# A change to a kernel

A Trainium2 kernel in raw Bass. Each change is traced through the code before it is run; then its result is given, and at the end why.

## The inputs

The reference program's inputs, by name, type and shape:

~~~text
x: float32 [3125, 128]
src: int32 [100000]
dst: int32 [100000]
L0_gnn_W1: float32 [128, 256]
L0_gnn_b1: float32 [256]
L0_gnn_W2: float32 [256, 128]
L0_gnn_b2: float32 [128]
L1_gnn_W1: float32 [128, 16]
L1_gnn_b1: float32 [16]
L1_gnn_W2: float32 [16, 128]
L1_gnn_b2: float32 [128]
L2_gnn_W: float32 [128, 128]
L2_gnn_att_src: float32 [4, 32]
L2_gnn_att_dst: float32 [4, 32]
L2_gnn_bias: float32 [128]
L2_gnn_W_res: float32 [128, 128]
L2_gnn_bn_gamma: float32 [128]
L2_gnn_bn_beta: float32 [128]
L2_gnn_bn_mean: float32 [128]
L2_gnn_bn_var: float32 [128]
L3_gnn_Wn: float32 [128, 128]
L3_gnn_bn: float32 [128]
L3_gnn_WQ: float32 [4, 128, 128]
L3_gnn_bQ: float32 [4, 128]
L3_gnn_WK: float32 [4, 128, 128]
L3_gnn_bK: float32 [4, 128]
L3_gnn_WV: float32 [4, 128, 128]
L3_gnn_bV: float32 [4, 128]
L3_gnn_WO: float32 [4, 128, 128]
L3_gnn_bO: float32 [4, 128]
L3_gnn_ln_g: float32 [4, 128]
L3_gnn_ln_b: float32 [4, 128]
L3_gnn_Wout: float32 [128, 128]
L3_gnn_bout: float32 [128]
~~~

## The kernel

This version passes the check below. Parts that the changes do not touch are left out, as marked.

~~~python
from contextlib import ExitStack
import numpy as np
import concourse.bass as bass
from concourse import mybir
FP32, BF16, FP16, I32 = mybir.dt.float32, mybir.dt.bfloat16, mybir.dt.float16, mybir.dt.int32
FP32R = mybir.dt.float32r
ALU = mybir.AluOpType
ACT = mybir.ActivationFunctionType
AX = mybir.AxisListType
N, E, D = 3125, 100000, 128
T = 125
NT = N // T
C4 = 4 * T
NC = (NT + 3) // 4
FULL = NT - 3 * NC
CHUNKS = [(T * (3 * c + min(c, FULL)), T * (3 * c + 3 + min(c + 1, FULL))) for c in range(NC)]
NO_EDGE = -1.0e30
TINY = 2.0 ** -60
EP = 128
SPAN = 12 * EP
ROWS = (E + SPAN - 1) // SPAN
NG = ROWS * SPAN // EP
LAST = E - (ROWS - 1) * SPAN
CELL, PAIRS = 25, N // 25
# ... lines 25 to 30 left out
class Marks:
    def __init__(self, sem):
        self.sem, self.n = sem, 0
    def inc(self, ins, by=1):
        ins.then_inc(self.sem, by)
        self.n += by
        return self.n
def chain(eng, marks, ins):
    eng.wait_ge(marks.sem, marks.inc(ins))
WIDE = T - T % 16
LANDED = 32
def load_rows(eng, out, in_, landed):
    eng.dma_start(out[0:WIDE], in_[0:WIDE]).then_inc(landed, 16)
    eng.dma_start(out[WIDE:T], in_[WIDE:T]).then_inc(landed, 16)
def pairs_of_blocks(eng, step):
    with eng.Fori(0, NT // 2) as i:
        step(2 * i, 0, i)
        step(2 * i + 1, 1, i)
    step(NT - 1, 0, NT // 2)
class Norm:
    def __init__(self, sem, name, stat, x, h, spare, relu=True):
        self.scales_ready, self.scalar_done = sem(f"{name}_scales"), sem(f"{name}_scalar")
# ... lines 53 to 76 stand in the diff
        chain(dve, m, dve.tensor_tensor(half, half, half, ALU.mult))
        dve.tensor_scalar(mean, mean, 0.5, None, ALU.mult)
        chain(dve, m, dve.tensor_scalar(var, var, 1.0 / D, 1e-5, ALU.mult, ALU.add))
        dve.scalar_tensor_tensor(out=var, in0=half, scalar=0.25, in1=var, op0=ALU.mult, op1=ALU.add).then_inc(self.scales_ready, 1)
        dve.wait_ge(self.scalar_done, 1)
# ... lines 82 to 89 stand in the diff
            chain(dve, m, dve.tensor_scalar(rest, rest, 0.0, None, ALU.max))
        dve.wait_ge(self.scalar_done, 2)
def twice(pairs):
    return pairs[:, :, 1:2].bitcast(FP16)
def prepare(nc, G):
    with ExitStack() as ctx:
        sb = lambda name, shape, dt=FP32: ctx.enter_context(nc.sbuf_tensor(name, shape, dt))
        ps = lambda name, shape, dt=FP32: ctx.enter_context(nc.psum_tensor(name, shape, dt))
        sem = lambda name: ctx.enter_context(nc.semaphore(name))
# ... lines 99 to 104 left out
        rows = sb("rows", [PAIRS, 2, NG])
# ... lines 106 to 111 left out
        work = sb("ln_work", [T, NT, D])
        stat = sb("ln_stat", [T, 4, NT])
# ... lines 114 to 126 left out
        turned = sem("turned")
        x, h, ident, kp = G["x"], G["h"], G["ident"], G["kp"]
        norm = Norm(sem, "norm0", stat, x, h, work)
        bounds = (0, WIDTHS[0] - 1, WIDTHS[0], CELL - 1)
        with nc.Block() as block:
            @block.sync
            def _(sp):
                full = (ROWS - 1) * SPAN
# ... lines 135 to 172 left out
            def _(act):
                norm.scalar(act)
            @block.vector
            def _(dve):
# ... lines 177 to 206 left out
                for k in range(4):
                    j, column = k // 2, k % 2
# ... lines 209 to 230 left out
def build_counts(nc, G):
    SLOTS, RING = PAIRS // NT, 4
# ... lines 233 to 244 left out
    with ExitStack() as ctx:
        sb = lambda name, shape, dt=FP32: ctx.enter_context(nc.sbuf_tensor(name, shape, dt))
        ps = lambda name, shape, dt=FP32: ctx.enter_context(nc.psum_tensor(name, shape, dt))
        sem = lambda name: ctx.enter_context(nc.semaphore(name))
# ... lines 249 to 261 left out
        ranges, h, sums, ident, kp = G["ranges"], G["h"], G["agg"], G["ident"], G["kp"]
# ... lines 263 to 469 left out
        self.tiles, self.filled, self.read = tiles, filled, read
# ... lines 471 to 474 left out
    def fill(self, pe, name, i):
        q = self.first[name] + i
        before = q - len(self.tiles)
        if before >= 0:
            who = self.readers[before]
            pe.wait_ge(self.read[who], self.readers[:before + 1].count(who))
        return self.tiles[q % len(self.tiles)]
    def full(self, eng, name, i):
        q = self.first[name] + i
        eng.wait_ge(self.filled, q + 1)
        return self.tiles[q % len(self.tiles)]
    def done(self, eng, name, n=None):
        at = self.first[name]
        who = self.readers[at]
        n = n or next((k for k in range(at, len(self.readers) + 1)
                       if k in self.first.values() and k > at or k == len(self.readers))) - at
        eng.wait_ge(self.read[who], self.readers[:at + n].count(who))
def bank_set(nc, ctx, name, stages, count=4):
    tiles = [ctx.enter_context(nc.psum_tensor(f"{name}_bank{k}", [128, 512], FP32)) for k in range(count)]
    filled = ctx.enter_context(nc.semaphore(f"{name}_filled"))
    read = {who: ctx.enter_context(nc.semaphore(f"{name}_read_{who}")) for who in ("act", "dve")}
    return Banks(tiles, filled, read, stages)
def tiles_of(c):
    a, z = CHUNKS[c]
    return range(a // T, z // T)
def pe_turn(pe, banks, name, src, width, ident):
    for c in range(NC):
        bank = banks.fill(pe, name, c)
        for j, t in enumerate(tiles_of(c)):
            last = pe.transpose(bank[0:width, j * T:(j + 1) * T], src[:, t, 0:width], ident[0:T, 0:T])
        last.then_inc(banks.filled, 1)
def pe_columns(pe, banks, name, weight, src):
    for c, (a, z) in enumerate(CHUNKS):
        bank = banks.fill(pe, name, c)
        pe.matmul(bank[0:weight.shape[1], 0:z - a], weight, src[:, a:z], start=True, stop=True).then_inc(banks.filled, 1)
# ... lines 510 to 512 left out
        bank = banks.fill(pe, name, c)
# ... lines 514 to 518 left out
def act_columns(act, banks, name, out, rows=128, func=None, bias=None, scale=1.0):
    for c, (a, z) in enumerate(CHUNKS):
        bank = banks.full(act, name, c)
        if bias is None:
            last = act.activation(out[:, a:z], bank[0:rows, 0:z - a], func or ACT.Copy, scale=scale)
        else:
            last = act.activation(out[:, a:z], bank[0:rows, 0:z - a], func or ACT.Identity, bias=bias, scale=scale)
        last.then_inc(banks.read["act"], 1)
def rows_view(bank, c, width):
    n = len(tiles_of(c))
    return bank[0:T, 0:n * width].rearrange("p (t d) -> p t d", d=width)
def layers_0_1(nc, G):
    HID = 16
    SLOTS, EARLY = 9, 6
    with ExitStack() as ctx:
        sb = lambda name, shape, dt=FP32: ctx.enter_context(nc.sbuf_tensor(name, shape, dt))
        ps = lambda name, shape, dt=FP32: ctx.enter_context(nc.psum_tensor(name, shape, dt))
        sem = lambda name: ctx.enter_context(nc.semaphore(name))
        x, h, agg, ident = G["x"], G["h"], G["agg"], G["ident"]
        work = sb("work0", [T, NT, D])
        stat = sb("stat0", [T, 4, NT])
# ... lines 540 to 568 left out
        every = lambda v, n: v.unsqueeze(1).broadcast_to([T, NT, n])
        loads, groups, last_use = [], [], [0] * SLOTS
        held = {}
# ... lines 572 to 609 left out
                def _(pool):
                    pool.memset(u_wide[:, :, HID:], 0.0).then_inc(u_cleared, 1)
# ... lines 612 to 630 left out
                def _(act):
                    act.wait_ge(deg_ready, 1)
                    act.activation(G["dinv"][:, :], G["dinv"][:, :], ACT.Sqrt).then_inc(deg_root, 1)
                    act.wait_ge(weights_in, 16 * 8)
                    for j in range(2):
                        act_columns(act, banks, f"hid{j}", hid[j], func=ACT.Relu, bias=b1[:, j:j + 1])
                    norms[0].scalar(act)
                    act_columns(act, banks, "h1", cols)
# ... lines 639 to 667 left out
        with ExitStack() as convs:
            vcols = convs.enter_context(nc.sbuf_tensor("vcols", [128, N], FP32))
            counts += [convs.enter_context(nc.sbuf_tensor(f"counts{p}", [T, N], FP32)) for p in range(EARLY, SLOTS)]
            sum_ps = [convs.enter_context(nc.psum_tensor(f"conv_sum{c}", [128, C4], FP32)) for c in range(NC)]
            rows_ps = convs.enter_context(nc.psum_tensor("conv_rows", [T, NT * HID], FP32))
# ... lines 673 to 675 left out
                def _(sp):
                    for i in range(EARLY, len(loads)):
                        load(sp, i)
# ... lines 679 to 699 left out
                def _(act):
                    for r in range(2):
                        act.wait_ge(group_used, half_groups * (r + 1))
                        if r:
                            act.wait_ge(rows_turned, r)
                        for c, (a, z) in enumerate(CHUNKS):
                            act.activation(vcols[:, a:z], sum_ps[c][:, 0:z - a], ACT.Copy).then_inc(sum_copied, 1)
# ... lines 707 to 726 left out
                def _(pe):
                    pe_turn(pe, banks, "v", conv, HID, ident)
                    banks.done(pe, "v")
                    pe_rows(pe, banks, "y", [vcols], [cw2[:, :]])
                @block.scalar
                def _(act):
                    act_columns(act, banks, "v", vcols, rows=HID)
                    act.wait_ge(soft_in, 1)
                    act.activation(work[:, :, :], work[:, :, :], ACT.Exp).then_inc(soft_out, 1)
                    act.wait_ge(soft_in, 2)
                    act.activation(small[:, 1, :], small[:, 1, :], ACT.Ln).then_inc(soft_out, 1)
                    norms[1].scalar(act)
# ... lines 739 to 762 left out
        self.who = ["act" if c in by_act else "dve" for c in range(NC)]
    def credit(self, eng, who):
        eng.sem_inc(self.copied[who], self.who.count(who))
    def count(self, unit, c):
        who = self.who[c]
        return unit * self.who.count(who) + (self.who[:c + 1].count(who) + self.who.count(who))
# ... lines 769 to 785 left out
def graph_attention(nc, G):
    HEADS, CH, SLOPE, EPS = 4, 32, 0.2, 1e-5
    LN2 = float(np.log(2.0))
    PIECES = ((0, 8), (8, 16), (16, 24), (24, 25))
    NP, RING, LAG = len(PIECES), 3, 2
    UNITS, SET = HEADS * NT, 4
    with ExitStack() as ctx:
        sem = lambda name: ctx.enter_context(nc.semaphore(name))
        sbo = lambda name, shape, dt=FP32: ctx.enter_context(nc.sbuf_tensor(name, shape, dt))
        x, h, ident = G["x"], G["h"], G["ident"]
        res = sbo("res", [T, NT, D])
        vals = G["h_mem"][:, 0:NT * D].rearrange("p (t h w) -> p t h w", t=NT, h=HEADS)
# ... lines 798 to 801 left out
        neg = sbo("neg", [T, NT, HEADS])
# ... lines 803 to 835 left out
                def _(pool):
                    pool.memset(att[:, :], 0.0).then_inc(att_zero, 1)
# ... lines 838 to 855 left out
                def _(act):
                    act_columns(act, banks, "h", cols)
                    act_columns(act, banks, "vcols", vcols)
                    act.wait_ge(lines_ready, 2)
                    act.activation(lines_turned[:, :, :], lines_ps[:, :, :], ACT.Copy).then_inc(lines_copied, 1)
# ... lines 861 to 882 left out
        with ExitStack() as loop:
# ... lines 884 to 889 left out
            bank = [loop.enter_context(nc.psum_tensor(f"gturned{r}", [T, 2, 512], FP32)) for r in range(RING)]
# ... lines 891 to 899 left out
            exp_done = sem("gexp_done")
# ... lines 901 to 904 left out
            sum_ready = sem("gsum_ready")
# ... lines 906 to 910 left out
            with nc.Block() as block:
                @block.sync
                def _(sp):
                    def load_lines(half, g):
                        if half:
                            sp.wait_ge(logits_made, 2 * NT * half - 1 + g)
                        for j in range(2):
                            one = G["lines_dram"][j, :, :].rearrange("(h t) p -> h (t p)", h=HEADS)[2 * half + g:2 * half + g + 1, :]
# ... lines 919 to 932 left out
                def _(dve):
# ... lines 934 to 940 left out
                    def maximum(n):
# ... lines 942 to 945 left out
                        here = row[n % RING][:, :]
# ... lines 947 to 1035 left out
        with ExitStack() as post:
            sb = lambda name, shape, dt=FP32: post.enter_context(nc.sbuf_tensor(name, shape, dt))
            work = sb("work2", [T, NT, D])
            stat = sb("stat2", [T, 4, NT])
            total = sb("total", [T, NT, HEADS])
            rows = sb("rows2", [T, 5, D])
# ... lines 1042 to 1044 left out
            post_dve = sem("l2post_dve")
            norm = Norm(sem, "norm3", stat, x, h, work)
            own_in, own_out = sem("own_in"), sem("own_out")
            with nc.Block() as block:
                @block.sync
                def _(sp):
                    for k, name in enumerate(("bias", "bn_gamma", "bn_beta", "bn_mean", "bn_var")):
                        sp.dma_start(rows[:, k, :], G[f"L2_gnn_{name}"].unsqueeze(0).broadcast_to([T, D])).then_inc(rows_in, 16)
# ... lines 1053 to 1062 left out
                def _(dve):
                    m = Marks(post_dve)
                    every = lambda k: rows[:, k, :].unsqueeze(1).broadcast_to([T, NT, D])
# ... lines 1066 to 1079 left out
                    bias, gamma, beta, mean, root = (rows[:, k, :] for k in range(5))
# ... lines 1081 to 1088 left out
                    chain(dve, m, dve.tensor_scalar(res[:, :, :], work[:, :, :], 0.0, -1.0, ALU.max, ALU.add))
                    dve.tensor_scalar(work[:, :, :], work[:, :, :], 0.0, None, ALU.min).then_inc(elu_in, 1)
                    chain(dve, m, dve.tensor_tensor(x[:, :, :], x[:, :, :], res[:, :, :], ALU.add))
                    dve.wait_ge(elu_out, 1)
                    chain(dve, m, dve.tensor_tensor(x[:, :, :], x[:, :, :], work[:, :, :], ALU.add))
                    norm.vector(dve, m)
def transformer(nc, G):
# ... lines 1096 to 1101 stand in the diff
        msg = msg_mem[0:T, 0:NT * D].rearrange("p (t d) -> p t d", d=D)
# ... lines 1103 to 1216 stand in the diff
                    ps = lambda name, shape, dt=FP32: loop.enter_context(nc.psum_tensor(name, shape, dt))
                    def sem(name):
# ... lines 1219 to 1245 stand in the diff
                        to, q, c = (b + 1, 1 - p, c + AHEAD) if c + AHEAD < NC else (b + 2, p, c + AHEAD - NC)
                        if not (isinstance(to, int) and to >= NT):
                            act_on(to, q, c)
                    def over_blocks(eng, step):
                        with eng.Fori(0, NT // 2 - 1) as i:
                            step(2 * i, 0)
                            step(2 * i + 1, 1)
                        for b in range(NT - 3, NT):
                            step(b, b % 2)
# ... lines 1255 to 1266 stand in the diff
                                pool.tensor_copy(q_high[p][:, :], q[:, bass.ds(b * T, T)]).then_inc(q_staged, 1)
                                pool.wait_ge(q_staged, 2 * b + 1)
# ... lines 1269 to 1276 stand in the diff
                            def scores(b, p, c):
                                a, z = CHUNKS[c]
                                if c == 0:
                                    pe.wait_ge(q_staged, 2 * b + 2)
                                before = c - S_BANKS if c >= S_BANKS else max(k for k in range(NC) if k % S_BANKS == c) - NC
                                pe.wait_ge(scores_read, b * NC + (before + 1 + NC))
                                z += (z - a) % 2
# ... lines 1284 to 1287 left out
                                last.then_inc(scores_ready, 1)
                            def weigh(b, p, c):
                                if c == 0:
                                    pe.wait_ge(sum_read, b + 1)
                                turned.wait_copied(pe, b, c)
# ... lines 1293 to 1295 left out
                                if c == NC - 1:
                                    last.then_inc(sum_ready, 1)
                            def turn(b, p, c):
                                pe.wait_ge(exp_done, b * NC + (c + 1))
# ... lines 1300 to 1303 left out
                            def step(b, p):
                                for c in range(NC):
                                    ahead(b, p, c, scores)
                                    turn(b, p, c)
                                    if c:
                                        weigh(b, p, c - 1)
                                weigh(b, p, NC - 1)
# ... lines 1311 to 1316 left out
                        def _(act):
# ... lines 1318 to 1324 left out
                            def step(b, p):
# ... lines 1326 to 1337 left out
                        def _(dve):
# ... lines 1339 to 1341 left out
                            def maximum(b, p, c):
# ... lines 1343 to 1347 left out
                                dve.sem_inc(G["passed"], 1)
                                dve.tensor_tensor_reduce(out=row[p][:, a:z], in0=s_ps[c % S_BANKS][:, 0:z - a], in1=bias[p][0:T, a:z],
                                                         scale=1.0, scalar=-3.0e38, op0=ALU.add, op1=ALU.max,
                                                         accum_out=top[p][:, c:c + 1]).then_inc(scores_read, 1)
                                if c == NC - 1:
                                    dve.wait_ge(scores_read, b * NC + 2 * NC)
                                    dve.sem_inc(G["passed"], 1)
                                    dve.tensor_reduce(neg[p][:, :], top[p][:, :], AX.X, ALU.max, negate=True).then_inc(max_done, 1)
                            def finish(b, p):
                                dve.wait_ge(sum_ready, b + 1)
                                dve.reciprocal(inv[p][:, :], sum_ps[p][:, D:D + 1]).then_inc(inv_done, 1)
                                dve.wait_ge(inv_done, b + 1)
                                dve.tensor_scalar(msg[:, bass.ds(b, 1), :], sum_ps[p][:, 0:D].unsqueeze(1), inv[p][:, :],
                                                  G["has_in"][:, bass.ds(b, 1)], ALU.mult, ALU.mult).then_inc(sum_read, 1)
                            def step(b, p):
                                for c in range(NC):
                                    ahead(b, p, c, maximum)
                                    if c not in ACT_COPIES["attention"]:
                                        turned.copy(dve, "dve", b, c, bank[c % T_BANKS], wcol[c % T_BANKS])
                                finish(b, p)
                            for c in range(NC):
                                maximum(0, 0, c)
                            for c in range(AHEAD):
# ... lines 1371 to 1402 stand in the diff
                            for c in range(NC + 1):
                                if c < NC:
                                    ts = tiles_of(c)
                                    bank = banks.full(dve, "out", c)
                                    part = slice(ts[0], ts[-1] + 1)
                                    dve.tensor_tensor(work[:, part, :], rows_view(bank, c, D), h[:, part, :], ALU.add).then_inc(banks.read["dve"], 1)
# ... lines 1409 to 1425 stand in the diff
          "L2_gnn_W", "L2_gnn_att_src", "L2_gnn_att_dst", "L2_gnn_bias", "L2_gnn_W_res",
          "L2_gnn_bn_gamma", "L2_gnn_bn_beta", "L2_gnn_bn_mean", "L2_gnn_bn_var",
          "L3_gnn_Wn", "L3_gnn_bn", "L3_gnn_WQ", "L3_gnn_bQ", "L3_gnn_WK", "L3_gnn_bK",
          "L3_gnn_WV", "L3_gnn_bV", "L3_gnn_WO", "L3_gnn_bO", "L3_gnn_ln_g", "L3_gnn_ln_b",
          "L3_gnn_Wout", "L3_gnn_bout"]
def program(nc, ins, out):
    with ExitStack() as ctx:
        sb = lambda name, shape, dt=FP32: ctx.enter_context(nc.sbuf_tensor(name, shape, dt))
        dram = lambda name, shape, dt=FP32: nc.dram_tensor(name, shape, dt).ap()
        G = dict(ins)
# ... lines 1436 to 1442 left out
        G["ident"] = sb("ident", [128, 128])
        G["dinv"] = sb("dinv", [T, NT])
        G["has_in"] = sb("has_in", [T, NT])
        G["passed"] = ctx.enter_context(nc.semaphore("passed"))
# ... lines 1447 to 1475 left out
~~~

## The check

Each version is built for the chip and then run in the instruction-level simulator with its race detector on. The run must end, and the outputs must be finite and agree with the reference within bounds. A version can fail by a data race, a semaphore race, a deadlock, NaN or inf, wrong values, a read of memory that it has not written, or a refusal by the build. The simulator fills memory that was never written with NaN and refuses most reads of bytes that still belong to an earlier tile.

## Change 1, to the kernel above

~~~diff
--- before.py
+++ after.py
@@ -53,24 +53,9 @@
         self.sems = [self.scales_ready, self.scalar_done]
         self.stat, self.x, self.h, self.parts, self.relu = stat, x, h, spare[:, :, 0:6], relu
         self.by_act = NT // 2 if relu else NT * 2 // 5
-    def scalar(self, act):
-        mean, root, shift = (self.stat[:, k, :] for k in range(3))
-        act.wait_ge(self.scales_ready, 1)
-        act.activation(root, root, ACT.Sqrt).then_inc(self.scalar_done, 1)
-        act.wait_ge(self.scales_ready, 2)
-        for t in range(self.by_act):
-            last = act.activation(self.h[:, t, :], self.x[:, t, :], ACT.Relu if self.relu else ACT.Identity,
-                                  bias=shift[:, t:t + 1], scale=root[:, t:t + 1])
-        last.then_inc(self.scalar_done, 1)
-    def tile_statistics(self, dve, t):
-        return dve.bn_stats(self.parts[:, t, :], self.x[:, t, :])
-    def vector(self, dve, m, have_statistics=False):
+    def scales(self, dve, m):
         mean, var, shift, half = (self.stat[:, k, :] for k in range(4))
         of = lambda k: self.parts[:, :, k]
-        if not have_statistics:
-            for t in range(NT):
-                last = self.tile_statistics(dve, t)
-            chain(dve, m, last)
         dve.tensor_tensor(half, of(1), of(4), ALU.subtract)
         dve.tensor_tensor(mean, of(1), of(4), ALU.add)
         chain(dve, m, dve.tensor_tensor(var, of(2), of(5), ALU.add))
@@ -82,8 +67,30 @@
         chain(dve, m, dve.reciprocal(var, var))
         chain(dve, m, dve.scalar_tensor_tensor(out=shift, in0=mean, scalar=-1.0, in1=var, op0=ALU.mult, op1=ALU.mult))
         dve.sem_inc(self.scales_ready, 1)
+    def root(self, act):
+        act.wait_ge(self.scales_ready, 1)
+        act.activation(self.stat[:, 1, :], self.stat[:, 1, :], ACT.Sqrt).then_inc(self.scalar_done, 1)
+        act.wait_ge(self.scales_ready, 2)
+    def tile_by_act(self, act, t):
+        return act.activation(self.h[:, t, :], self.x[:, t, :], ACT.Relu if self.relu else ACT.Identity,
+                              bias=self.stat[:, 2, t:t + 1], scale=self.stat[:, 1, t:t + 1])
+    def tile_by_dve(self, dve, t):
+        return dve.tensor_scalar(self.h[:, t, :], self.x[:, t, :], self.stat[:, 0, t:t + 1], self.stat[:, 1, t:t + 1],
+                                 ALU.subtract, ALU.mult)
+    def scalar(self, act):
+        self.root(act)
+        for t in range(self.by_act):
+            last = self.tile_by_act(act, t)
+        last.then_inc(self.scalar_done, 1)
+    def tile_statistics(self, dve, t):
+        return dve.bn_stats(self.parts[:, t, :], self.x[:, t, :])
+    def vector(self, dve, m):
+        for t in range(NT):
+            last = self.tile_statistics(dve, t)
+        chain(dve, m, last)
+        self.scales(dve, m)
         for t in range(self.by_act, NT):
-            last = dve.tensor_scalar(self.h[:, t, :], self.x[:, t, :], mean[:, t:t + 1], var[:, t:t + 1], ALU.subtract, ALU.mult)
+            last = self.tile_by_dve(dve, t)
         chain(dve, m, last)
         if self.relu:
             rest = self.h[:, self.by_act:, :]
@@ -1096,6 +1103,8 @@
     LAYERS, EPS = 4, 1e-5
     SCALE = float(1.0 / np.sqrt(D))
     S_BANKS = T_BANKS = 3
+    BV, BO, GAIN, SHIFT = range(4)
+    LOADS, AFTER = {False: 9, True: 5}, {False: 3, True: 0}
     with ExitStack() as ctx:
         sbo = lambda name, shape, dt=FP32: ctx.enter_context(nc.sbuf_tensor(name, shape, dt))
         x, h, ident, msg_mem = G["x"], G["h"], G["ident"], G["agg"]
@@ -1103,114 +1112,125 @@
         cols = sbo("cols3", [128, N])
         work = sbo("work3", [T, NT, D])
         stat = sbo("stat3", [T, 4, NT])
-        def every(v):
-            return v.unsqueeze(1).broadcast_to([T, NT, D])
-        def project(tag, w_src, b_src, into_x):
-            with ExitStack() as pre:
-                w = pre.enter_context(nc.sbuf_tensor(f"w_{tag}", [D, D], FP32))
-                b = pre.enter_context(nc.sbuf_tensor(f"b_{tag}", [T, D], FP32))
-                banks = bank_set(nc, pre, tag, [("h", NC, "act"), ("out", NC, "dve")])
-                loaded = pre.enter_context(nc.semaphore(f"{tag}_loaded"))
-                added = pre.enter_context(nc.semaphore(f"{tag}_added"))
-                stored = pre.enter_context(nc.semaphore(f"{tag}_stored"))
-                with nc.Block() as block:
-                    @block.sync
-                    def _(sp):
-                        sp.dma_start(w[:, :], w_src).then_inc(loaded, 16)
-                        sp.dma_start(b[:, :], b_src.unsqueeze(0).broadcast_to([T, D])).then_inc(loaded, 16)
-                        if into_x:
-                            sp.wait_ge(added, NC)
-                            load_rows(sp, G["out"].rearrange("(t p) d -> p t d", p=T), x[:, :, :], stored)
-                            sp.wait_ge(stored, LANDED)
-                    @block.tensor
-                    def _(pe):
-                        pe_turn(pe, banks, "h", h, D, ident)
-                        banks.done(pe, "h")
-                        pe.wait_ge(loaded, 32)
-                        pe_rows(pe, banks, "out", [cols], [w[:, :]])
-                    @block.scalar
-                    def _(act):
-                        act_columns(act, banks, "h", cols)
-                    @block.vector
-                    def _(dve):
-                        dve.wait_ge(loaded, 32)
-                        for c in range(NC):
-                            ts = tiles_of(c)
-                            bank = banks.full(dve, "out", c)
-                            wide = b[:, :].unsqueeze(1).broadcast_to([T, len(ts), D])
-                            part = slice(ts[0], ts[-1] + 1)
-                            if into_x:
-                                dve.tensor_tensor(work[:, part, :], rows_view(bank, c, D), wide, ALU.add).then_inc(banks.read["dve"], 1)
-                                dve.wait_ge(banks.read["dve"], c + 1)
-                                dve.tensor_tensor(x[:, part, :], x[:, part, :], work[:, part, :], ALU.add).then_inc(added, 1)
-                            else:
-                                dve.tensor_tensor(h[:, part, :], rows_view(bank, c, D), wide, ALU.add).then_inc(banks.read["dve"], 1)
-        project("node_in", G["L3_gnn_Wn"], G["L3_gnn_bn"], False)
-        with ExitStack() as lctx:
-            sb = lambda name, shape, dt=FP32: lctx.enter_context(nc.sbuf_tensor(name, shape, dt))
-            w = sb("w3", [D, 4, D])
-            bq = sb("bq", [D, 2])
-            rows = sb("rows3", [T, 4, D])
-            q = sb("q", [D, N])
-            k_high = sb("k_high", [D, N + 1], FP32R)
-            k_low = sb("k_low", [D, N + 1], FP32R)
-            vals = sb("vals3", [T, NT, D + 1])
-            with nc.Fori(0, LAYERS) as l:
-                used = []
+        w = sbo("w3", [D, 4, D])
+        bq = sbo("bq", [D, 2])
+        affine = sbo("affine", [D, 2])
+        rows = sbo("rows3", [T, 4, D])
+        q = sbo("q", [D, N])
+        k_high = sbo("k_high", [D, N + 1], FP32R)
+        k_low = sbo("k_low", [D, N + 1], FP32R)
+        vals = sbo("vals3", [T, NT, D + 1])
+        bias = [sbo(f"abias{p}", [128, N]) for p in range(2)]
+        def one_row(name, l):
+            return G[f"L3_gnn_{name}"][l:l + 1, :] if isinstance(l, int) else G[f"L3_gnn_{name}"][bass.ds(l, 1), :]
+        def load_column(sp, out, row, loaded):
+            with nc.allow_non_contiguous_dma(reason="a row as a column"):
+                sp.dma_start(out, row.rearrange("a d -> d a")).then_inc(loaded, 16)
+        def load_row(sp, k, row, loaded):
+            sp.dma_start(rows[:, k, :], row.broadcast_to([T, D])).then_inc(loaded, 16)
+        def load_projections(sp, l, loaded):
+            for j, name in enumerate(("WQ", "WK", "WV")):
+                sp.dma_start(w[:, j, :], G[f"L3_gnn_{name}"][l, :, :]).then_inc(loaded, 16)
+            for j, name in enumerate(("bQ", "bK")):
+                load_column(sp, bq[:, j:j + 1], one_row(name, l), loaded)
+            load_row(sp, BV, one_row("bV", l), loaded)
+        with ExitStack() as pre:
+            banks = bank_set(nc, pre, "node_in", [("h", NC, "act"), ("cols", NC, "act"), ("rows", NC, "dve")])
+            bn = pre.enter_context(nc.sbuf_tensor("bn", [D, 1], FP32))
+            loaded = pre.enter_context(nc.semaphore("node_in_loaded"))
+            with nc.Block() as block:
+                @block.sync
+                def _(sp):
+                    sp.dma_start(w[:, 3, :], G["L3_gnn_Wn"]).then_inc(loaded, 16)
+                    bn_row = G["L3_gnn_bn"].unsqueeze(0)
+                    load_column(sp, bn[:, :], bn_row, loaded)
+                    load_projections(sp, 0, loaded)
+                    load_row(sp, BO, one_row("bO", 0), loaded)
+                    load_row(sp, SHIFT, bn_row, loaded)
+                    sp.wait_ge(loaded, 160)
+                @block.gpsimd
+                def _(pool):
+                    pool.memset(rows[:, GAIN, :], 1.0)
+                    pool.memset(vals[:, :, D:D + 1], 1.0)
+                    for part in (k_high, k_low):
+                        pool.memset(part[:, N:N + 1].bitcast(FP32), 0.0)
+                @block.tensor
+                def _(pe):
+                    pe_turn(pe, banks, "h", h, D, ident)
+                    banks.done(pe, "h")
+                    pe.wait_ge(loaded, 32)
+                    pe_columns(pe, banks, "cols", w[:, 3, :], q)
+                    pe_rows(pe, banks, "rows", [q], [w[:, 3, :]])
+                @block.scalar
+                def _(act):
+                    act_columns(act, banks, "h", q)
+                    act.wait_ge(loaded, 32)
+                    act_columns(act, banks, "cols", cols, bias=bn[:, :])
+                @block.vector
+                def _(dve):
+                    for c in range(NC):
+                        ts = tiles_of(c)
+                        bank = banks.full(dve, "rows", c)
+                        dve.tensor_copy(h[:, ts[0]:ts[-1] + 1, :], rows_view(bank, c, D)).then_inc(banks.read["dve"], 1)
+        def layer(l, last, tag):
+            used = []
+            with ExitStack() as held:
+                def kept_sem(name):
+                    s = held.enter_context(nc.semaphore(f"{tag}_{name}"))
+                    used.append(s)
+                    return s
+                bias_in = [kept_sem(f"abias_in{p}") for p in range(2)]
+                loaded = kept_sem("ahead_in")
+                def load_ahead(sp, l, last):
+                    sp.dma_start(w[:, 3, :], G["L3_gnn_WO"][l, :, :]).then_inc(loaded, 16)
+                    for k, name in enumerate(("ln_g", "ln_b")):
+                        load_column(sp, affine[:, k:k + 1], one_row(name, l), loaded)
+                    if last:
+                        sp.dma_start(w[:, 0, :], G["L3_gnn_Wout"]).then_inc(loaded, 16)
+                        load_row(sp, BV, G["L3_gnn_bout"].unsqueeze(0), loaded)
+                    else:
+                        load_projections(sp, l + 1, loaded)
+                def load_affine(sp, l, last):
+                    if not last:
+                        load_row(sp, GAIN, one_row("ln_g", l), loaded)
+                        load_row(sp, SHIFT, one_row("ln_b", l), loaded)
+                        load_row(sp, BO, one_row("bO", l + 1), loaded)
                 with ExitStack() as pre:
-                    banks = bank_set(nc, pre, "qkv", [
-                        ("h", NC, "act"), ("q", NC, "act"), ("k", NC, "dve"), ("v", NC, "dve")])
-                    loaded = pre.enter_context(nc.semaphore("qkv_loaded"))
-                    scaled = pre.enter_context(nc.semaphore("bq_scaled"))
-                    high_made = pre.enter_context(nc.semaphore("k_high_made"))
-                    k_all = pre.enter_context(nc.sbuf_tensor("k_all", [D, N], FP32))
-                    used += [banks.filled, *banks.read.values(), loaded, scaled, high_made]
+                    banks = bank_set(nc, pre, f"{tag}_qkv", [("k", NC, "dve"), ("q", NC, "act"), ("v", NC, "dve")])
+                    scaled = pre.enter_context(nc.semaphore(f"{tag}_bq_scaled"))
+                    high_made = pre.enter_context(nc.semaphore(f"{tag}_k_high_made"))
+                    used += [banks.filled, *banks.read.values(), scaled, high_made]
                     with nc.Block() as block:
                         @block.sync
                         def _(sp):
-                            for j, name in enumerate(("WQ", "WK", "WV", "WO")):
-                                sp.dma_start(w[:, j, :], G[f"L3_gnn_{name}"][l, :, :]).then_inc(loaded, 16)
-                            for j, name in enumerate(("bQ", "bK")):
-                                with nc.allow_non_contiguous_dma(reason="a bias as a column"):
-                                    sp.dma_start(bq[:, j:j + 1], G[f"L3_gnn_{name}"][bass.ds(l, 1), :].rearrange("a d -> d a")).then_inc(loaded, 16)
-                            for j, name in enumerate(("bV", "bO", "ln_g", "ln_b")):
-                                sp.dma_start(rows[:, j, :], G[f"L3_gnn_{name}"][bass.ds(l, 1), :].broadcast_to([T, D])).then_inc(loaded, 16)
-                        @block.gpsimd
-                        def _(pool):
-                            pool.memset(vals[:, :, D:D + 1], 1.0)
-                            for part in (k_high, k_low):
-                                pool.memset(part[:, N:N + 1].bitcast(FP32), 0.0)
+                            for p in range(2):
+                                sp.dma_start(bias[p][:, :], G["bias_dram"][p, :, :]).then_inc(bias_in[p], 16)
                         @block.tensor
                         def _(pe):
-                            pe_turn(pe, banks, "h", h, D, ident)
-                            banks.done(pe, "h")
-                            pe.wait_ge(loaded, 160)
+                            pe_columns(pe, banks, "k", w[:, 1, :], cols)
                             pe_columns(pe, banks, "q", w[:, 0, :], cols)
-                            pe_columns(pe, banks, "k", w[:, 1, :], cols)
                             pe_rows(pe, banks, "v", [cols], [w[:, 2, :]])
                         @block.scalar
                         def _(act):
-                            act_columns(act, banks, "h", cols)
+                            for c, (a, z) in enumerate(CHUNKS):
+                                bank = banks.full(act, "k", c)
+                                act.activation(k_high[:, a:z], bank[:, 0:z - a], ACT.Identity, bias=bq[:, 1:2]).then_inc(high_made, 1)
                             act.wait_ge(scaled, 1)
                             act_columns(act, banks, "q", q, bias=bq[:, 0:1], scale=SCALE)
-                            for c, (a, z) in enumerate(CHUNKS):
-                                banks.done(act, "k", c + 1)
-                                act.activation(k_high[:, a:z], k_all[:, a:z], ACT.Copy).then_inc(high_made, 1)
                         @block.vector
                         def _(dve):
-                            dve.wait_ge(loaded, 160)
                             dve.tensor_scalar(bq[:, 0:1], bq[:, 0:1], SCALE, None, ALU.mult).then_inc(scaled, 1)
                             for c, (a, z) in enumerate(CHUNKS):
                                 bank = banks.full(dve, "k", c)
-                                dve.tensor_scalar(k_all[:, a:z], bank[:, 0:z - a], bq[:, 1:2], None, ALU.add).then_inc(banks.read["dve"], 1)
-                            for c, (a, z) in enumerate(CHUNKS):
                                 dve.wait_ge(high_made, c + 1)
-                                dve.tensor_tensor(k_low[:, a:z], k_all[:, a:z], k_high[:, a:z].bitcast(FP32), ALU.subtract)
+                                dve.scalar_tensor_tensor(out=k_low[:, a:z], in0=bank[:, 0:z - a], scalar=bq[:, 1:2],
+                                                         in1=k_high[:, a:z].bitcast(FP32), op0=ALU.add, op1=ALU.subtract
+                                                         ).then_inc(banks.read["dve"], 1)
                             for c in range(NC):
                                 ts = tiles_of(c)
                                 bank = banks.full(dve, "v", c)
                                 dve.tensor_tensor(vals[:, ts[0]:ts[-1] + 1, 0:D], rows_view(bank, c, D),
-                                                  rows[:, 0, :].unsqueeze(1).broadcast_to([T, len(ts), D]), ALU.add
+                                                  rows[:, BV, :].unsqueeze(1).broadcast_to([T, len(ts), D]), ALU.add
                                                   ).then_inc(banks.read["dve"], 1)
                 with ExitStack() as loop:
                     lsb = lambda name, shape, dt=FP32: loop.enter_context(nc.sbuf_tensor(name, shape, dt))
@@ -1219,27 +1239,26 @@
                         s = loop.enter_context(nc.semaphore(name))
                         used.append(s)
                         return s
-                    row = [lsb(f"arow{p}", [T, N]) for p in range(2)]
-                    bias = [lsb(f"abias{p}", [128, N]) for p in range(2)]
-                    wcol = [lsb(f"awcol{k}", [T, C4]) for k in range(T_BANKS)]
-                    q_high = [lsb(f"q_high{p}", [D, T], FP32R) for p in range(2)]
-                    q_low = [lsb(f"q_low{p}", [D, T], FP32R) for p in range(2)]
-                    top = [lsb(f"atop{p}", [T, NC]) for p in range(2)]
-                    neg = [lsb(f"aneg{p}", [T, 1]) for p in range(2)]
-                    inv = [lsb(f"ainv{p}", [T, 1]) for p in range(2)]
-                    s_ps = [ps(f"scores{k}", [T, C4]) for k in range(S_BANKS)]
-                    bank = [ps(f"aturned{k}", [T, C4]) for k in range(T_BANKS)]
-                    sum_ps = [ps(f"asum{p}", [T, D + 1]) for p in range(2)]
-                    bias_in = [sem(f"abias_in{p}") for p in range(2)]
-                    q_staged = sem("q_staged")
-                    scores_ready = sem("scores_ready")
-                    scores_read = sem("scores_read")
-                    max_done = sem("amax_done")
-                    exp_done = sem("aexp_done")
-                    sum_ready = sem("asum_ready")
-                    sum_read = sem("asum_read")
-                    inv_done = sem("ainv_done")
-                    turned = Turned(T_BANKS, sem("aturned_ready"), {k: sem(f"acopied_{k}") for k in ("act", "dve")},
+                    row = [lsb(f"{tag}_arow{p}", [T, N]) for p in range(2)]
+                    wcol = [lsb(f"{tag}_awcol{k}", [T, C4]) for k in range(T_BANKS)]
+                    q_high = [lsb(f"{tag}_q_high{p}", [D, T], FP32R) for p in range(2)]
+                    q_low = [lsb(f"{tag}_q_low{p}", [D, T], FP32R) for p in range(2)]
+                    top = [lsb(f"{tag}_atop{p}", [T, NC]) for p in range(2)]
+                    neg = [lsb(f"{tag}_aneg{p}", [T, 1]) for p in range(2)]
+                    inv = [lsb(f"{tag}_ainv{p}", [T, 1]) for p in range(2)]
+                    s_ps = [ps(f"{tag}_scores{k}", [T, C4]) for k in range(S_BANKS)]
+                    bank = [ps(f"{tag}_aturned{k}", [T, C4]) for k in range(T_BANKS)]
+                    sum_ps = [ps(f"{tag}_asum{p}", [T, D + 1]) for p in range(2)]
+                    q_staged = sem(f"{tag}_q_staged")
+                    scores_ready = sem(f"{tag}_scores_ready")
+                    scores_read = sem(f"{tag}_scores_read")
+                    max_done = sem(f"{tag}_amax_done")
+                    exp_done = sem(f"{tag}_aexp_done")
+                    sum_ready = sem(f"{tag}_asum_ready")
+                    sum_read = sem(f"{tag}_asum_read")
+                    residual_done = sem(f"{tag}_residual_done")
+                    inv_done = sem(f"{tag}_ainv_done")
+                    turned = Turned(T_BANKS, sem(f"{tag}_aturned_ready"), {k: sem(f"{tag}_acopied_{k}") for k in ("act", "dve")},
                                     ACT_COPIES["attention"])
                     AHEAD = 2
                     def ahead(b, p, c, act_on):
@@ -1255,12 +1274,21 @@
                     with nc.Block() as block:
                         @block.sync
                         def _(sp):
-                            def step(b, p, i2):
+                            load_ahead(sp, l, last)
+                            def step(b, p):
                                 sp.wait_ge(scores_read, b * NC + 1)
                                 sp.dma_start(bias[p][:, :], G["bias_dram"][b, :, :]).then_inc(bias_in[p], 16)
-                            pairs_of_blocks(sp, step)
+                            with sp.Fori(1, NT // 2) as i:
+                                step(2 * i, 0)
+                                step(2 * i + 1, 1)
+                            step(NT - 1, 0)
+                            sp.wait_ge(residual_done, 3 * NT)
+                            load_affine(sp, l, last)
+                            sp.wait_ge(loaded, 16 * (LOADS[last] + AFTER[last]))
                         @block.gpsimd
                         def _(pool):
+                            if last:
+                                pool.wait_ge(loaded, 16 * LOADS[last])
                             def step(b, p, i2):
                                 pool.wait_ge(scores_read, b * NC + 1)
                                 pool.sem_inc(G["passed"], 1)
@@ -1269,8 +1297,19 @@
                                 pool.sem_inc(G["passed"], 1)
                                 pool.tensor_tensor(q_low[p][:, :], q[:, bass.ds(b * T, T)], q_high[p][:, :].bitcast(FP32),
                                                    ALU.subtract).then_inc(q_staged, 1)
+                                here = h[:, bass.ds(b, 1), :]
+                                one = lambda k: rows[:, k, :].unsqueeze(1)
+                                pool.tensor_tensor(here, here, one(GAIN), ALU.mult).then_inc(residual_done, 1)
+                                pool.wait_ge(residual_done, 3 * b + 1)
+                                pool.sem_inc(G["passed"], 1)
+                                pool.tensor_tensor(here, here, one(SHIFT), ALU.add).then_inc(residual_done, 1)
+                                pool.wait_ge(residual_done, 3 * b + 2)
+                                pool.sem_inc(G["passed"], 1)
+                                pool.tensor_tensor(here, here, one(BO), ALU.add).then_inc(residual_done, 1)
+                                if last:
+                                    there = x[:, bass.ds(b, 1), :]
+                                    pool.tensor_tensor(there, there, one(BV), ALU.add)
                             pairs_of_blocks(pool, step)
-                            pool.tensor_tensor(h[:, :, :], h[:, :, :], every(rows[:, 1, :]), ALU.add)
                         @block.tensor
                         def _(pe):
                             pe.sem_inc(turned.ready, 2 * NC)
@@ -1371,32 +1410,44 @@
                                 maximum(1, 1, c)
                             over_blocks(dve, step)
                 with ExitStack() as post:
-                    banks = bank_set(nc, post, "attn_out", [("msg", NC, "act"), ("out", NC, "dve")])
+                    banks = bank_set(nc, post, f"{tag}_attn_out", [("msg", NC, "act"), ("out", NC, "dve"), ("normed", NC, "act")])
                     psem = lambda name: post.enter_context(nc.semaphore(name))
-                    post_done = psem("l3_post_dve")
-                    normed = psem("l3_normed")
-                    affine_done = psem("l3_affine_pool")
-                    norm = Norm(psem, "l3_norm", stat, work, h, msg, relu=False)
-                    used += [banks.filled, *banks.read.values(), post_done, normed, affine_done, *norm.sems]
-                    SHARE = NT * 2 // 3
+                    post_done = psem(f"{tag}_post_dve")
+                    normed = {who: psem(f"{tag}_normed_{who}") for who in ("act", "dve")}
+                    norm = Norm(psem, f"{tag}_norm", stat, work, h, msg, relu=False)
+                    used += [banks.filled, *banks.read.values(), post_done, *normed.values(), *norm.sems]
+                    owner = ["act" if t in (3, 7, 11, 15) else "dve" for t in range(NT)]
                     with nc.Block() as block:
                         @block.tensor
                         def _(pe):
                             pe_turn(pe, banks, "msg", msg, D, ident)
                             banks.done(pe, "msg")
                             pe_rows(pe, banks, "out", [cols], [w[:, 3, :]])
+                            for c in range(NC):
+                                ts = tiles_of(c)
+                                for who in ("act", "dve"):
+                                    pe.wait_ge(normed[who], owner[:ts[-1] + 1].count(who))
+                                bank = banks.fill(pe, "normed", c)
+                                for j, t in enumerate(ts):
+                                    end = pe.transpose(bank[:, j * T:(j + 1) * T], h[:, t, :], ident[0:T, 0:T])
+                                end.then_inc(banks.filled, 1)
                         @block.scalar
                         def _(act):
                             act_columns(act, banks, "msg", cols)
-                            norm.scalar(act)
-                        def affine(eng, m, a, z):
-                            for k, op in ((2, ALU.mult), (3, ALU.add)):
-                                chain(eng, m, eng.tensor_tensor(h[:, a:z, :], h[:, a:z, :],
-                                                                rows[:, k, :].unsqueeze(1).broadcast_to([T, z - a, D]), op))
-                        @block.gpsimd
-                        def _(pool):
-                            pool.wait_ge(normed, 1)
-                            affine(pool, Marks(affine_done), SHARE, NT)
+                            norm.root(act)
+                            def evacuate(c):
+                                a, z = CHUNKS[c]
+                                bank = banks.full(act, "normed", c)
+                                act.activation(cols[:, a:z], bank[:, 0:z - a], ACT.Identity, bias=affine[:, 1:2], scale=affine[:, 0:1]
+                                               ).then_inc(banks.read["act"], 1)
+                            done = 0
+                            for n, t in enumerate(t for t in range(NT) if owner[t] == "act"):
+                                norm.tile_by_act(act, t).then_inc(normed["act"], 1)
+                                if n:
+                                    evacuate(done)
+                                    done += 1
+                            for c in range(done, NC):
+                                evacuate(c)
                         @block.vector
                         def _(dve):
                             m = Marks(post_done)
@@ -1409,17 +1460,44 @@
                                 if c:
                                     banks.done(dve, "out", c)
                                     for t in tiles_of(c - 1):
-                                        last = norm.tile_statistics(dve, t)
-                            chain(dve, m, last)
-                            norm.vector(dve, m, have_statistics=True)
-                            dve.sem_inc(normed, 1)
-                            affine(dve, m, 0, SHARE)
+                                        end = norm.tile_statistics(dve, t)
+                            chain(dve, m, end)
+                            norm.scales(dve, m)
+                            for t in range(NT):
+                                if owner[t] == "dve":
+                                    norm.tile_by_dve(dve, t).then_inc(normed["dve"], 1)
+                if not last:
                     with nc.Block() as block:
                         @block.sync
                         def _(sp):
                             for s in {s.num: s for s in used}.values():
                                 sp.sem_clear(s)
-        project("node_out", G["L3_gnn_Wout"], G["L3_gnn_bout"], True)
+        with nc.Fori(0, LAYERS - 1) as l:
+            layer(l, False, "l3")
+        layer(LAYERS - 1, True, "l3_last")
+        with ExitStack() as final:
+            banks = bank_set(nc, final, "node_out", [("out", NC, "dve")])
+            stored = final.enter_context(nc.semaphore("out_stored"))
+            with nc.Block() as block:
+                @block.sync
+                def _(sp):
+                    out = G["out"].rearrange("(t p) d -> p t d", p=T)
+                    for c in range(NC):
+                        ts = tiles_of(c)
+                        part = slice(ts[0], ts[-1] + 1)
+                        sp.wait_ge(banks.read["dve"], c + 1)
+                        load_rows(sp, out[:, part, :], x[:, part, :], stored)
+                    sp.wait_ge(stored, LANDED * NC)
+                @block.tensor
+                def _(pe):
+                    pe_rows(pe, banks, "out", [cols], [w[:, 0, :]])
+                @block.vector
+                def _(dve):
+                    for c in range(NC):
+                        ts = tiles_of(c)
+                        bank = banks.full(dve, "out", c)
+                        here = x[:, ts[0]:ts[-1] + 1, :]
+                        dve.tensor_tensor(here, here, rows_view(bank, c, D), ALU.add).then_inc(banks.read["dve"], 1)
 INPUTS = ["x", "src", "dst",
           "L0_gnn_W1", "L0_gnn_b1", "L0_gnn_W2", "L0_gnn_b2",
           "L1_gnn_W1", "L1_gnn_b1", "L1_gnn_W2", "L1_gnn_b2",
~~~

### Trace

1. Hunks in order.
 - Norm is split into `scales`, `root`, `tile_by_act`, `tile_by_dve`; buffers stat, parts, h, x; semaphores scales_ready, scalar_done.
 - Constants: row indices BV, BO, GAIN, SHIFT and the LOADS and AFTER counts.
 - `project` goes; w, bq, affine, rows, q, k_high, k_low, vals and bias become long-lived. A `pre` block for node_in has three bank stages and one semaphore `loaded`.
 - `layer` is new: bias_in and `loaded` are held for the whole layer; the qkv block takes K first and drops k_all.
 - Attention block: SP prefetches weights; Pool updates h per block under residual_done, and in the last layer x as well, with no increment.
 - Post block: PE transposes normed h, ACT evacuates into cols with affine.
 - Clears run only when not last; the last layer is peeled; `final` adds into x and stores by chunk.

2. Norm split. `scales` ends with `dve.sem_inc(self.scales_ready, 1)` after chained writes; `root` waits 1, takes the root, signals, then waits 2. DVE's remaining `scalar_done, 1` wait is met by root. `vector` keeps statistics, scales, tiles and the wait for 2, and `scalar` still gives the second increment. Closed.

3. Constants against the calls. Non-last `load_ahead`: WO, two columns, three projections, two columns, BV: 9. Then `load_affine`: 3. Total 12, wait 192. Last: WO, two columns, Wout, bout: 5, AFTER 0, wait 80. Both waits ask for every increment issued, so neither is ambiguous.

4. The node_in block, DMA side. SP issues in this order on `loaded`: Wn into w[:,3]; bn into the column; WQ, WK, WV; bQ, bK; bV; bO; SHIFT. That is 2+6+2 = 10 DMAs, 160 in total. SP waits 160 only at its end.
 PE has `pe.wait_ge(loaded, 32)` and then reads `w[:, 3, :]`. ACT has `act.wait_ge(loaded, 32)` and then reads `bn`.
 Does 32 mean that Wn and bn have landed? SP puts no wait between the second DMA and the third, so all ten can be in flight before either reader passes. Increments from WQ, the bQ column or a row broadcast count toward 32 just as those of Wn and bn do. The Trainium skill's DMA page says completion is not FIFO per issuing engine, and that two DMAs in flight sharing one semaphore let a wait pass before the earlier one has landed. Nothing in the block holds the other eight back: they write disjoint bytes, and SP waits on nothing first.
 PE's earlier `banks.done(pe, "h")` only delays PE; it orders no DMA. This wait can therefore be met by different increments, and the reads of w[:,3] and bn are not ordered behind their writes. The removed `project` issued two loads and waited 32, and the removed qkv block issued ten and waited 160; each asked for the total. The new one asks for a prefix. This suspicion stays open as a fault.

5. The same block, compute side. NT = 25, NC = 7; chunks 0 to 3 hold four tiles, 4 to 6 three. Stage "h" fills 0..6, "cols" 7..13, "rows" 14..20 over four banks. ACT writes q from "h"; PE waits for all seven before reading q. DVE overwrites h from "rows", after the transposes of h. Pool fills GAIN with ones, vals column D and the extra column N of k_high and k_low, all before the block ends. The read of q is closed by `banks.done(pe, "h")`, the overwrite of h by DVE's wait for the "rows" fills, and Pool's fills by the block's end.

6. qkv block. PE fills K in banks 0..3; ACT writes k_high and increments high_made; DVE waits c+1, reads the same bank and only then releases it. PE's fifth fill waits for DVE's first read, which follows ACT's read. One PSUM input and one SBUF input on DVE is legal by the PSUM page. ACT waits `scaled` after K, and DVE issued that scale before its K loop, so no cycle. bq column 0 is scaled while column 1 is read: disjoint. The bytes of w, bq and BV come from node_in's final wait of 160 or from the previous attention block's wait of 192.

7. Bias prefetch. Blocks 0 and 1 load in qkv; the attention SP goes on at b = 2, waiting 15 on scores_read. PE's wait for b=0, c=0 is `before = 6 - 7 = -1`, hence 7, which implies an initial credit of 7. So 15 means that block 1's first maximum is over and block 0's reads are finished. At b = 12 the wait is 85, and at b = 24 it is 169; the same relation holds. DVE's bias wait is in left-out lines.

8. Attention prefetch and Pool. w[:,0..2], bq and BV were last read in qkv, w[:,3] in node_in or the preceding post block. Pool increments residual_done 3 times per block: 1,2,3; at b=12, 37,38,39; at b=24, 73,74,75. It waits for the first and second before the dependent operation. SP waits 75 before `load_affine` replaces GAIN, SHIFT and BO. In the last layer, Pool waits 80 before x + BV, exactly the total. GpSimd operands are all SBUF. Closed.

9. Residual arithmetic. Layer 0: h·1 + bn + bO, matching an h made without its bias. Later layers: normed·ln_g + ln_b + next bO, while cols receives the affine normed values through the per-partition `affine` columns. The values agree.

10. Post block. ACT owns tiles 3, 7, 11, 15. Its tile 3 precedes tile 7 and `evacuate(0)`; PE's chunk 0 needs act ≥ 1 and dve ≥ 3. Chunk 2 needs 3 and 9, and evacuate(2) follows tile 15; chunk 6 needs 4 and 21. DVE waits on no evacuation, so there is no cycle. cols is overwritten only after PE's "out" matmuls, since "normed" filling follows them in PE order.

11. Clears and final. `used` includes bias_in and `loaded`, and clears sit in a separate block after SP's total wait. Final reads w[:,0] = Wout, landed by the wait of 80; DVE adds each chunk into x, SP waits c+1, and 14 stores end at 224 = 32·7. Space: affine adds 8 bytes per partition, k_all and the biases leave qkv and project; growth at the peak is small.

12. Weighing. Steps 5 to 11 close on printed lines. The outstanding fault is step 4, met in the transformer's first block: a threshold of 32 on a semaphore that ten in-flight DMAs raise. The early reads of w[:,3] and bn would be a data race arising from the same wait, but the ambiguity of the wait is the root and is present on every schedule. The forecast is a semaphore race on `loaded` in node_in; the remaining doubt is whether the detector treats one queue's increments as ordered.

Verdict before the run: it fails with a semaphore race (chance of passing: 22 in 100).

### Result

The version failed with a semaphore race.

~~~text
SemaphoreRace: Activation (I-27841) waits for semaphore $210 node_in_loaded >= 32, which can be met by SP (I-27729) (incremented it to 16), SP (I-27730) (incremented it to 32) and also by SP (I-27737) (incremented it to 144), SP (I-27738) (incremented it to 160): on hardware the wait may pass after either.
~~~

## Trying a fix

Step 4 found this fault. The semaphore named `node_in_loaded` is `loaded` there; 16 and 32 belong to the Wn and `bn` DMAs, 144 and 160 to the BO and SHIFT rows. ACT is reported, and PE has the same prefix wait. The two early loads need a semaphore of their own.

~~~diff
--- before.py
+++ after.py
@@ -1139,14 +1139,15 @@
             bn = pre.enter_context(nc.sbuf_tensor("bn", [D, 1], FP32))
             loaded = pre.enter_context(nc.semaphore("node_in_loaded"))
+            first_in = pre.enter_context(nc.semaphore("node_in_first"))
             with nc.Block() as block:
                 @block.sync
                 def _(sp):
-                    sp.dma_start(w[:, 3, :], G["L3_gnn_Wn"]).then_inc(loaded, 16)
+                    sp.dma_start(w[:, 3, :], G["L3_gnn_Wn"]).then_inc(first_in, 16)
                     bn_row = G["L3_gnn_bn"].unsqueeze(0)
-                    load_column(sp, bn[:, :], bn_row, loaded)
+                    load_column(sp, bn[:, :], bn_row, first_in)
                     load_projections(sp, 0, loaded)
                     load_row(sp, BO, one_row("bO", 0), loaded)
                     load_row(sp, SHIFT, bn_row, loaded)
-                    sp.wait_ge(loaded, 160)
+                    sp.wait_ge(loaded, 128)
                 @block.gpsimd
                 def _(pool):
@@ -1159,5 +1160,5 @@
                     pe_turn(pe, banks, "h", h, D, ident)
                     banks.done(pe, "h")
-                    pe.wait_ge(loaded, 32)
+                    pe.wait_ge(first_in, 32)
                     pe_columns(pe, banks, "cols", w[:, 3, :], q)
                     pe_rows(pe, banks, "rows", [q], [w[:, 3, :]])
@@ -1165,5 +1166,5 @@
                 def _(act):
                     act_columns(act, banks, "h", q)
-                    act.wait_ge(loaded, 32)
+                    act.wait_ge(first_in, 32)
                     act_columns(act, banks, "cols", cols, bias=bn[:, :])
                 @block.vector
~~~

Only Wn and `bn` raise `first_in`, so 32 is its full total for both PE and ACT. The other eight DMAs total 128, which SP awaits before the block ends. One more semaphore is held, only in this block. The layer's own waits of 192 and 80 already ask for totals. The remaining risk is a later fault that this early stop hid, with the left-out bias waits of the attention block the least visible part. Chance of passing: 77 in 100.

The patched version stopped with an error in the simulator.

~~~text
RuntimeError: Attempt to update semaphore #113 l3_last_acopied_act but uncleared and last updated by turned
~~~

### A second try, on top of the first

The run no longer reports `node_in_loaded`; another fault that the first one hid now shows. #113 is handed out as `l3_last_acopied_act` while it still holds what it counted as `turned` in `prepare`. Leaving an ExitStack frees a number and does not clear it. `node_in_loaded` was $210 and `first_in` likely takes 211. One layer takes 3 + 5 + 12 + 8 = 28 semaphores, so `l3` ends at 239 and `l3_last` passes 255 after its sixteenth, `residual_done`; freed numbers then likely follow. The peeled call `layer(LAYERS - 1, True, "l3_last")` set this off. Without `first_in` the wrap comes one later. The last layer has to start from semaphores at zero: those of `l3` are, since each looped layer clears `used`. Sharing them covers every name of the layer, not only #113.

~~~diff
--- before.py
+++ after.py
@@ -1174,9 +1174,18 @@
                         bank = banks.full(dve, "rows", c)
                         dve.tensor_copy(h[:, ts[0]:ts[-1] + 1, :], rows_view(bank, c, D)).then_inc(banks.read["dve"], 1)
+        sems = {}
         def layer(l, last, tag):
             used = []
+            def own(name):
+                key = name[len(tag):]
+                if key not in sems:
+                    sems[key] = ctx.enter_context(nc.semaphore(name))
+                return sems[key]
+            def own_banks(stack, name, stages):
+                tiles = [stack.enter_context(nc.psum_tensor(f"{name}_bank{k}", [128, 512], FP32)) for k in range(4)]
+                return Banks(tiles, own(f"{name}_filled"), {who: own(f"{name}_read_{who}") for who in ("act", "dve")}, stages)
             with ExitStack() as held:
                 def kept_sem(name):
-                    s = held.enter_context(nc.semaphore(f"{tag}_{name}"))
+                    s = own(f"{tag}_{name}")
                     used.append(s)
                     return s
@@ -1198,7 +1207,7 @@
                         load_row(sp, BO, one_row("bO", l + 1), loaded)
                 with ExitStack() as pre:
-                    banks = bank_set(nc, pre, f"{tag}_qkv", [("k", NC, "dve"), ("q", NC, "act"), ("v", NC, "dve")])
-                    scaled = pre.enter_context(nc.semaphore(f"{tag}_bq_scaled"))
-                    high_made = pre.enter_context(nc.semaphore(f"{tag}_k_high_made"))
+                    banks = own_banks(pre, f"{tag}_qkv", [("k", NC, "dve"), ("q", NC, "act"), ("v", NC, "dve")])
+                    scaled = own(f"{tag}_bq_scaled")
+                    high_made = own(f"{tag}_k_high_made")
                     used += [banks.filled, *banks.read.values(), scaled, high_made]
                     with nc.Block() as block:
@@ -1238,5 +1247,5 @@
                     ps = lambda name, shape, dt=FP32: loop.enter_context(nc.psum_tensor(name, shape, dt))
                     def sem(name):
-                        s = loop.enter_context(nc.semaphore(name))
+                        s = own(name)
                         used.append(s)
                         return s
@@ -1412,6 +1421,6 @@
                             over_blocks(dve, step)
                 with ExitStack() as post:
-                    banks = bank_set(nc, post, f"{tag}_attn_out", [("msg", NC, "act"), ("out", NC, "dve"), ("normed", NC, "act")])
-                    psem = lambda name: post.enter_context(nc.semaphore(name))
+                    banks = own_banks(post, f"{tag}_attn_out", [("msg", NC, "act"), ("out", NC, "dve"), ("normed", NC, "act")])
+                    psem = own
                     post_done = psem(f"{tag}_post_dve")
                     normed = {who: psem(f"{tag}_normed_{who}") for who in ("act", "dve")}
~~~

Both calls of `layer` now use the same 28 semaphores, and the third looped layer clears all of them before the last one starts. The last layer adds no numbers, so `node_out` with its four should end near 243, below 256. The last layer repeats its credits from zero exactly as a looped layer does. The semaphores stay held until the transformer ends, which is a small number. A fault in the last layer or in `final` may still be hidden. Chance of passing: 80 in 100.

The patched version passed the check.

The run confirms both patches together; the patched version was not run on a chip. The second cures its fault: `l3_last` now gets semaphores that the looped layers have cleared, with the peel and the prefetch kept. It gives up scoping, since the 28 stay held until `transformer` ends. The numbering (211, 239, 255, 243) and the order in which freed numbers return rest on lines not printed. The first try ran the `first_in` patch alone: its message no longer named the first fault, but the run stopped at the second. The sharing of semaphores was not run without `first_in`.

## Why change 1 failed

The Trainium skill's DMA page gives the first rule: completions are not FIFO per issuing engine, and a wait for less than the total of the DMAs in flight on a semaphore can pass before the earlier ones have landed. Before the change the waits on `loaded` in `project` and in the qkv block asked for that total.

A chip is exposed too. By that page's rule for k, a 125-partition row load uses 5 engines and posts 11 at once, so three row loads alone post 33 before any data lands. Actual stale reads here were not run.

The second message gives the other rule: a semaphore number may be raised under a new name only once it is clear of its last use. Before the change one traced layer body served all the layers and cleared its own `used`, so no second set was taken.

The trace in hindsight. The forecast was right, and by the real cause. Step 4 decided it. Recounted: 9 + 3 loads give 192, 5 give 80, block 2's bias wait is 15, the residual ends at 75, chunk 6 needs 4 and 21, and the stores end at 224.

The result settles step 12's doubt: the detector does not treat one SP queue's increments as ordered. The early reads that step 12 derives from the same wait are ordered in the patched version by `first_in`. Step 12's statement that steps 5 to 11 close on printed lines is false: step 7's credit of 7 was inferred, with its increment and DVE's bias wait in left-out lines, and step 11 missed the second set of semaphores; step 11's space remark was not summed.

The second fault lay outside what the trace counted: step 11 followed the clears and the space, but not the second set of 28 semaphores that the peeled layer takes.

To carry over. When loads are merged into one block, compare each reader's threshold with the total of all DMAs that can be in flight on that semaphore; a threshold meant for the first few needs a semaphore of its own, or the later loads must be issued only after a wait for the first ones. When a loop iteration is peeled, count the semaphores its second copy takes, and let it reuse the cleared ones, or clear each freed number before it is raised under a new name.
